# A change to a kernel

A Trainium2 kernel in Tile. Each change is traced through the code before it is run; then its result is given, and at the end why.

## The inputs

From the reference program:

~~~python
kernel_name = 'mk_macaron_d1_jaxref_r8_848dd0'
~~~

The reference program's inputs, by name, type and shape:

~~~text
L0_attn_x: float32 [8, 256, 128]
L0_attn_Wq: float32 [128, 128]
L0_attn_bq: float32 [128]
L0_attn_Wk: float32 [128, 32]
L0_attn_bk: float32 [32]
L0_attn_Wv: float32 [128, 32]
L0_attn_bv: float32 [32]
L0_attn_Wo: float32 [128, 128]
L0_attn_bo: float32 [128]
L0_ffn_Wqkv: float32 [6, 128, 3072]
L0_ffn_q_scale: float32 [6, 64]
L0_ffn_k_scale: float32 [6, 64]
L0_ffn_Wo: float32 [6, 1024, 128]
L0_ffn_ln_g: float32 [6, 128]
L0_ffn_ln_b: float32 [6, 128]
L0_ffn_W1: float32 [6, 128, 682]
L0_ffn_b1: float32 [6, 682]
L0_ffn_W2: float32 [6, 341, 128]
L0_ffn_b2: float32 [6, 128]
~~~

## The kernel

This version passes the check below. Lines that stand in the diff are not repeated here, as marked.

~~~python
# ... lines 1 to 3 stand in the diff
import concourse.tile as tile
from concourse import mybir
from concourse._compat import with_exitstack
F32 = mybir.dt.float32
F32R = mybir.dt.float32r
BF16 = mybir.dt.bfloat16
AF = mybir.ActivationFunctionType
ALU = mybir.AluOpType
AX = mybir.AxisListType
PSUM = bass.MemoryType.PSUM
B, T, D = 8, 256, 128
H, DH, W = 16, 64, 32
DEPTH = 6
DI = 341
NEG = -1e30
EPS = 1e-5
def _constants():
    f = np.float32
    half = np.arange(0, DH, 2, dtype=f)
    inv = (f(1.0) / np.power(f(10000.0), half / f(DH))).astype(f)
    t = np.arange(T, dtype=f)
    fr = (t[:, None] * inv[None, :]).astype(f)
    base = ((half + f(0.4 * DH)) / f(1.4 * DH)).astype(f)
    power = ((t - f(T // 2)) / f(W // 2)).astype(f)
    sc = np.power(base[None, :], power[:, None]).astype(f)
    iv = (f(1.0) / sc).astype(f)
    cos, sin = np.cos(fr).astype(f), np.sin(fr).astype(f)
    two = lambda a: np.concatenate([a, a], -1)
    sg = lambda a: np.concatenate([-a, a], -1)
    rope = np.stack([two(cos * sc), sg(sin * sc), two(cos * iv), sg(sin * iv)])
    rope = rope.reshape(4, 2, 128, DH).transpose(2, 0, 1, 3)
    fg = np.exp(-(np.arange(0, 8, 2, dtype=f) / f(8)) * np.log(f(10000.0))).astype(f)
    an = (t[:, None] * fg[None, :]).astype(f)
    cg, sn = np.cos(an).astype(f), np.sin(an).astype(f)
    c8 = np.repeat(cg, 2, axis=1)
    s8 = np.stack([-sn, sn], -1).reshape(T, 8)
    rg = np.stack([c8, s8]).reshape(2, 2, 128, 8).transpose(2, 0, 1, 3)
    r = np.arange(128) % W
    w = np.arange(128) // W
    key = np.arange(W)
    prev = np.where(key[None, :] >= r[:, None], 0.0, NEG)
    own = np.where(key[None, :] <= r[:, None], 0.0, NEG)
    m1 = np.concatenate([prev, own], 1)
    m0 = m1.copy()
    m0[w == 0, :W] = NEG
    lm = np.stack([m0, m1], 1)
    i = np.arange(128)
    ca = np.where(i[None, :] <= i[:, None], 0.0, NEG)
    cm = np.concatenate([np.zeros((128, 128)), ca], 1)
    cent = np.eye(128) - 1.0 / 128
    mean = np.full((128, 128), 1.0 / 128)
    return {
        "c_rope": np.ascontiguousarray(rope.reshape(128, -1), f),
        "c_rg": np.ascontiguousarray(rg.reshape(128, -1), f),
        "c_lm": np.ascontiguousarray(lm.reshape(128, -1), f),
        "c_cm": np.ascontiguousarray(cm, f),
        "c_id": np.eye(128, dtype=f),
# ... lines 61 to 84 stand in the diff
    mean = load_const("c_mean", 128)
    rope = load_const("c_rope", 4 * 2 * DH).rearrange("p (k t d) -> p k t d", k=4, t=2)
    rg = load_const("c_rg", 32).rearrange("p (k t d) -> p k t d", k=2, t=2)
    identb = const.tile([128, 128], BF16, name="identb")
# ... lines 89 to 291 stand in the diff
                            mm(orow[:, 128:256].rearrange("p (w r) -> p w r", w=4), v1, Dd[:, 5:9, dc], start=True, stop=False)
                        elif step == 1:
                            mm(orow[:, 128:160], v0, Dd[:, 4, dc], start=False, stop=True)
# ... lines 295 to 391 stand in the diff
                for e in range(2):
# ... lines 393 to 402 stand in the diff
                    V.tensor_copy(Q3[:, :, s, :], hf[:, 0:16, :])
                V.tensor_copy(Q3[:, :, 2, :], lf[:, 0:16, :])
                for j in range(4):
# ... lines 406 to 425 stand in the diff
                            gi = gb * per + i
# ... lines 427 to 447 stand in the diff
                            for kt in range(t + 1):
# ... lines 449 to 479 stand in the diff
def kernel(**inputs):
    import concourse.bacc as bacc
    from concourse.bass_utils import run_bass_kernel_spmd
    nc = bacc.Bacc("TRN2", target_bir_lowering=False, num_devices=1)
    arrays = {n: np.ascontiguousarray(inputs[n]) for n in _INS}
# ... lines 485 to 491 stand in the diff
~~~

## The check

Each version is built for the chip and then run in the instruction-level simulator with its race detector on. The run must end, and the outputs must be finite and agree with the reference within bounds. A version can fail by a data race, a semaphore race, a deadlock, NaN or inf, wrong values, a read of memory that it has not written, or a refusal by the build. The simulator fills memory that was never written with NaN and refuses most reads of bytes that still belong to an earlier tile. Tile gives a tile its slot at its first write; tiles of one tag take their slots in the order in which the code first writes them, while other ready work may be reordered; a deadlock over slots is found when the kernel is built.

## Change 1, to the kernel above

~~~diff
--- before.py
+++ after.py
@@ -1,3 +1,4 @@
+import heapq
 from contextlib import ExitStack
 import numpy as np
 import concourse.bass as bass
@@ -61,24 +62,48 @@
         "c_cent": np.ascontiguousarray(cent, f),
         "c_mean": np.ascontiguousarray(mean, f),
     }
+CFG = dict(order=0, big=3, gen=2, pw=7, wst=2, t1=4, t2=1, sq=1, QT=2, KT=2, Vt=4, e=1, p=2, PT=2, D=2, OT=2, fb=1, xs=2, wo=1, tab=2, na=0, P=16.0, tF=48.0, tL=235.0, dL=3.0, tO=48.0, tG=118.0,
+           K=dict(xs=-3.0, pjA=0.0, V0=1.3, pjB=1.95, V1=5.0, t1A=1.5, t2A=2.6, t1B=3.75, t2B=4.9, ssA=6.0, ssB=7.2, nA=8.3, nB=9.6, norm=10.1,
+                  T=19.25, S=24.35, max=28.0, sub=29.1, exp=30.4, den=31.6, Pn=32.9, tr=40.4, dma=41.7, hhA=53.65, hhB=55.0, Wo=59.8, X=61.5),
+           F=dict(cent=14.3, var=29.6, xn=33.0, gate=45.6, act=61.6, w2=77.8, res=80.3))
+class InOrder:
+    def __init__(self, tc, engine):
+        self.tc, self.engine, self.last = tc, engine, None
+    def __getattr__(self, name):
+        call = getattr(self.engine, name)
+        def issue(*args, **kw):
+            r = call(*args, **kw)
+            if self.last is not None:
+                info = mybir.DependencyInfo(mybir.DependencyClass.NoSync, mybir.DependencyReason.DATA)
+                self.tc.add_manual_dep(r.ins, self.last, info, reason="issue order")
+            self.last = r.ins.name
+            return r
+        return issue
 @with_exitstack
 def body(ctx: ExitStack, tc: tile.TileContext, out: bass.AP, a: dict, plan=None):
     nc = tc.nc
+    C = CFG
+    K = C["K"]
     pool = lambda name, bufs, **kw: ctx.enter_context(tc.tile_pool(name=name, bufs=bufs, **kw))
     const = pool("const", 1)
-    p1 = pool("p1", 1)
-    p2 = pool("p2", 2)
-    p3 = pool("p3", 3)
-    pw = pool("pw", 8)
-    ps_pj = pool("ps_pj", 2, space=PSUM)
-    ps_tr = pool("ps_tr", 1, space=PSUM)
-    ps_s = pool("ps_s", 2, space=PSUM)
-    ps_ms = pool("ps_ms", 3, space=PSUM)
-    mm = nc.tensor.matmul
-    V, S, G = nc.vector, nc.scalar, nc.gpsimd
+    sb = pool("sb", 2)
+    dram = pool("dram", 1, space=bass.MemoryType.DRAM)
+    ps_b = pool("ps_b", C["big"], space=PSUM)
+    ps_g = pool("ps_g", C["gen"], space=PSUM)
+    if C["order"]:
+        V, S, G, PE, SP = (InOrder(tc, e) for e in (nc.vector, nc.scalar, nc.gpsimd, nc.tensor, nc.sync))
+    else:
+        V, S, G, PE, SP = nc.vector, nc.scalar, nc.gpsimd, nc.tensor, nc.sync
+    mm = PE.matmul
+    def tl(shape, tag, bufs, dt=F32):
+        return sb.tile(shape, dt, tag=tag, name=tag, bufs=bufs)
+    def gen():
+        return ps_g.tile([128, 512], F32, tag="gen", name="gen")
+    def big():
+        return ps_b.tile([128, 1024], F32, tag="big", name="big")
     def load_const(name, cols):
         t = const.tile([128, cols], F32, name=name)
-        nc.sync.dma_start(t, a[name])
+        SP.dma_start(t, a[name])
         return t
     ident = load_const("c_id", 128)
     cent = load_const("c_cent", 128)
@@ -89,203 +114,252 @@
     V.tensor_copy(identb, ident)
     lmask = const.tile([128, 2, 64], BF16, name="lmask")
     cmask = const.tile([128, 256], BF16, name="cmask")
-    mst = p1.tile([128, 256], F32, tag="mst", name="mst")
-    nc.sync.dma_start(mst[:, 0:128], a["c_lm"])
+    mst = tl([128, 512], "sq", C["sq"])
+    SP.dma_start(mst[:, 0:128], a["c_lm"])
+    SP.dma_start(mst[:, 128:384], a["c_cm"])
     V.tensor_copy(lmask.rearrange("p t k -> p (t k)"), mst[:, 0:128])
-    mst = p1.tile([128, 256], F32, tag="mst", name="mst2")
-    nc.sync.dma_start(mst, a["c_cm"])
-    V.tensor_copy(cmask, mst)
+    V.tensor_copy(cmask, mst[:, 128:384])
     epsc = const.tile([128, 1], F32, name="epsc")
     V.memset(epsc, EPS)
-    XR = const.tile([128, B, T], F32, name="XR")
+    XRd = dram.tile([128, B, T], F32, name="XRd")
     X = const.tile([128, B, T + 1], F32, name="X")
     G.memset(X, 0.0)
     Ds = []
-    for i in range(3):
+    for i in range(C["D"]):
         d = const.tile([128, 9, 256], F32, name=f"D{i}")
         G.memset(d, 0.0)
         Ds.append(d)
     def split(hi, lo, src):
         S.copy(hi, src)
-        V.tensor_tensor(lo, src, hi.bitcast(F32), ALU.subtract)
+        G.tensor_tensor(lo, src, hi.bitcast(F32), ALU.subtract)
     def mm3(ps, lh, ll, rh, rl):
         mm(ps, lh, rh, start=True, stop=False)
         mm(ps, lh, rl, start=False, stop=False)
         mm(ps, ll, rh, start=False, stop=True)
-    def layernorm(src, n):
-        pc = ps_ms.tile([128, 512], F32, tag="ms", name="ln_c")
-        mm(pc[:, :n], cent, src, start=True, stop=True)
-        sq = p1.tile([128, n], F32, tag="ln_sq", name="ln_sq")
-        S.activation(sq, pc[:, :n], AF.Square)
-        mm(pc[:, n : 2 * n], mean, sq, start=True, stop=True)
-        var = pc[:, n : 2 * n]
-        r0 = p1.tile([128, n], F32, tag="ln_r", name="ln_r")
+    def ln_centre(src, n):
+        pc = gen()[:, :n]
+        mm(pc, cent, src, start=True, stop=True)
+        xc = tl([128, n], "ln_c", C["fb"])
+        S.copy(xc, pc)
+        sq = tl([128, n], "ln_s", C["fb"])
+        S.activation(sq, pc, AF.Square)
+        return xc, sq
+    def ln_scale(sq, n):
+        var = gen()[:, :n]
+        mm(var, mean, sq, start=True, stop=True)
+        r0 = tl([128, n], "ln_r", C["fb"])
         S.activation(r0, var, AF.Ln, bias=epsc)
         S.activation(r0, r0, AF.Exp, scale=-0.5)
-        t = p1.tile([128, n], F32, tag="ln_t", name="ln_t")
+        t = tl([128, n], "ln_s", C["fb"])
         V.scalar_tensor_tensor(t, var, EPS, r0, ALU.add, ALU.mult)
         G.tensor_tensor(t, t, r0, ALU.mult)
         V.scalar_tensor_tensor(t, t, 3.0, r0, ALU.subtract, ALU.mult)
-        return pc[:, :n], t
+        return t
+    def layernorm(src, n):
+        xc, sq = ln_centre(src, n)
+        return xc, ln_scale(sq, n)
     def load_qkv(l, blk):
-        st = p2.tile([128, 512], F32, tag="wst", name=f"wst{l}_{blk}")
-        nc.sync.dma_start(st, a["L0_ffn_Wqkv"][l, :, blk * 512 : (blk + 1) * 512])
-        wh = pw.tile([128, 512], F32R, tag="wh", name=f"wh{l}_{blk}")
-        wl = pw.tile([128, 512], F32R, tag="wl", name=f"wl{l}_{blk}")
-        G.tensor_copy(wh, st)
+        st = tl([128, 512], "wst", C["wst"])
+        SP.dma_start(st, a["L0_ffn_Wqkv"][l, :, blk * 512 : (blk + 1) * 512])
+        wh = tl([128, 512], "wh", C["pw"], F32R)
+        wl = tl([128, 512], "wl", C["pw"], F32R)
+        G.tensor_scalar(wh, st, 1.0, None, ALU.mult)
         G.tensor_tensor(wl, st, wh.bitcast(F32), ALU.subtract)
         return wh, wl
-    def load_small(l):
-        L = {}
-        wo = p2.tile([128, 8, 128], F32, tag="wo", name=f"wo{l}")
-        nc.sync.dma_start(wo, a["L0_ffn_Wo"][l].rearrange("(c p) d -> p c d", p=128))
-        L["wo"] = wo
-        w2 = p2.tile([128, 3, 128], F32, tag="w2", name=f"w2{l}")
+    def load_wo(l):
+        wo = tl([128, 8, 128], "wo", C["wo"])
+        SP.dma_start(wo, a["L0_ffn_Wo"][l].rearrange("(c p) d -> p c d", p=128))
+        layers[l]["wo"] = wo
+    def load_ffn(l):
+        L = layers[l]
+        w2 = tl([128, 3, 128], "w2", 1)
         G.memset(w2[64:128, 2, :], 0.0)
-        nc.sync.dma_start(w2[:, 0:2, :], a["L0_ffn_W2"][l, 0:256].rearrange("(c p) d -> p c d", p=128))
-        nc.sync.dma_start(w2[0:85, 2, :], a["L0_ffn_W2"][l, 256:341])
+        SP.dma_start(w2[:, 0:2, :], a["L0_ffn_W2"][l, 0:256].rearrange("(c p) d -> p c d", p=128))
+        SP.dma_start(w2[0:85, 2, :], a["L0_ffn_W2"][l, 256:341])
         L["w2"] = w2
-        w1 = p1.tile([128, 2, 384], F32, tag="w1s", name=f"w1s{l}")
+        w1 = tl([128, 2, 384], "w1s", 1)
         G.memset(w1[:, :, DI:384], 0.0)
-        nc.sync.dma_start(w1[:, :, 0:DI], a["L0_ffn_W1"][l].rearrange("p (g f) -> p g f", g=2))
-        cols = p2.tile([128, 10], F32, tag="cols", name=f"cols{l}")
+        SP.dma_start(w1[:, :, 0:DI], a["L0_ffn_W1"][l].rearrange("p (g f) -> p g f", g=2))
+        cols = tl([128, 10], "cols", 2)
         G.memset(cols, 0.0)
         for g in range(2):
             for c in range(3):
                 n = 128 if c < 2 else 85
                 o = g * DI + c * 128
-                nc.sync.dma_start(cols[0:n, 3 * g + c : 3 * g + c + 1], a["L0_ffn_b1"][l, o : o + n].rearrange("(p o) -> p o", o=1))
+                SP.dma_start(cols[0:n, 3 * g + c : 3 * g + c + 1], a["L0_ffn_b1"][l, o : o + n].rearrange("(p o) -> p o", o=1))
         for i, nm in enumerate(("L0_ffn_ln_g", "L0_ffn_ln_b", "L0_ffn_b2")):
-            nc.sync.dma_start(cols[:, 6 + i : 7 + i], a[nm][l].rearrange("(p o) -> p o", o=1))
+            SP.dma_start(cols[:, 6 + i : 7 + i], a[nm][l].rearrange("(p o) -> p o", o=1))
         L["cols"] = cols
-        pb = ps_ms.tile([128, 512], F32, tag="ms", name=f"pb{l}")
+        pb = gen()
         for i in range(6):
             mm(pb[:, i : i + 1], w1[:, i // 3, (i % 3) * 128 : (i % 3 + 1) * 128], cols[:, 7:8], start=True, stop=True)
-        b1 = p2.tile([128, 6], F32, tag="b1", name=f"b1{l}")
+        b1 = tl([128, 6], "b1", 2)
         V.tensor_tensor(b1, pb[:, 0:6], cols[:, 0:6], ALU.add)
         L["b1"] = b1
         w1f = w1.rearrange("p g f -> p (g f)")
         G.tensor_scalar(w1f, w1f, cols[:, 6:7], -0.5, ALU.mult, ALU.mult)
-        w1h = p2.tile([128, 6, 128], F32R, tag="w1h", name=f"w1h{l}")
-        w1l = p2.tile([128, 6, 128], F32R, tag="w1l", name=f"w1l{l}")
+        w1h = tl([128, 6, 128], "w1h", 1, F32R)
+        w1l = tl([128, 6, 128], "w1l", 1, F32R)
         w1hf = w1h.rearrange("p c f -> p (c f)")
-        G.tensor_copy(w1hf, w1f)
+        G.tensor_scalar(w1hf, w1f, 1.0, None, ALU.mult)
         G.tensor_tensor(w1l.rearrange("p c f -> p (c f)"), w1f, w1hf.bitcast(F32), ALU.subtract)
         L["w1"] = (w1h, w1l)
-        sb = p1.tile([128, 4, DH], F32, tag="scb", name=f"scb{l}")
+    def load_tab(l):
+        layers[l] = L = {}
+        sc = tl([128, 4, DH], "scb", 1)
         for i, nm in enumerate(("L0_ffn_q_scale", "L0_ffn_k_scale")):
             row = a[nm][l].rearrange("(o d) -> o d", o=1)
-            nc.sync.dma_start(sb[:, 2 * i, :], row.broadcast_to([128, DH]))
-            nc.sync.dma_start(sb[:, 2 * i + 1, 0:32], row[:, 32:64].broadcast_to([128, 32]))
-            nc.sync.dma_start(sb[:, 2 * i + 1, 32:64], row[:, 0:32].broadcast_to([128, 32]))
-        tb = p2.tile([128, 4, 2, DH], F32, tag="tab", name=f"tab{l}")
+            SP.dma_start(sc[:, 2 * i, :], row.broadcast_to([128, DH]))
+            SP.dma_start(sc[:, 2 * i + 1, 0:32], row[:, 32:64].broadcast_to([128, 32]))
+            SP.dma_start(sc[:, 2 * i + 1, 32:64], row[:, 0:32].broadcast_to([128, 32]))
+        tb = tl([128, 2, 2, 2, DH], "tab", C["tab"])
         for t in range(2):
-            G.tensor_tensor(tb[:, :, t, :], rope[:, :, t, :], sb, ALU.mult)
+            for cs in range(2):
+                G.tensor_tensor(tb[:, t, cs], rope[:, cs::2, t, :], sc[:, cs::2, :], ALU.mult)
         L["tab"] = tb
-        return L
     dcount = [0]
-    def attn_unit(l, b, o, L, xs):
-        xh, xl = xs
+    def attn_chain(u):
+        l, b, o = u["l"], u["b"], u["o"]
+        L = layers[l]
+        if o == 0:
+            yield K["xs"]
+            xh = tl([128, T], "xh", C["xs"], F32R)
+            xl = tl([128, T], "xl", C["xs"], F32R)
+            split(xh, xl, X[:, b, 0:T])
+            xs[b] = (xh, xl)
         tb = L["tab"]
-        QT = p2.tile([128, 4, T], F32, tag="QT", name="QT")
-        KT = p2.tile([128, 4, T], F32, tag="KT", name="KT")
-        Vt = p2.tile([128, 2, 512], F32, tag="Vt", name="Vt")
+        ss = tl([128, 2, 16], "ss", 2)
+        raw = []
+        for t, (tm, tv) in enumerate(((K["pjA"], K["V0"]), (K["pjB"], K["V1"]))):
+            tok = slice(t * 128, (t + 1) * 128)
+            yield tm
+            xh, xl = xs[b]
+            ps = big()
+            for kd in range(2):
+                wh, wl = L["qkv"][kd * 2 + o]
+                mm3(ps[:, kd * 512 : kd * 512 + 512], xh[:, tok], xl[:, tok], wh, wl)
+            yield K["t1" + "AB"[t]]
+            sq = tl([128, 1024], "sq", C["sq"])
+            S.activation(sq, ps, AF.Square)
+            t1 = tl([128, 1024], "t1", C["t1"])
+            t2 = tl([128, 1024], "t2", C["t2"])
+            V.tensor_tensor(t1.rearrange("p (k h d) -> p k h d", k=2, h=8), ps.rearrange("p (k h d) -> p k h d", k=2, h=8),
+                            tb[:, t, 0].rearrange("p k (o d) -> p k o d", o=1).broadcast_to([128, 2, 8, DH]), ALU.mult)
+            yield K["t2" + "AB"[t]]
+            t2v = t2.rearrange("p (k h y d) -> p k h y d", k=2, h=8, y=2)
+            psv = ps.rearrange("p (k h y d) -> p k h y d", k=2, h=8, y=2)
+            sv = tb[:, t, 1].rearrange("p k (o y d) -> p k o y d", o=1, y=2).broadcast_to([128, 2, 8, 2, 32])
+            V.tensor_tensor(t2v, psv[:, :, :, ::-1, :], sv, ALU.mult)
+            yield K["ss" + "AB"[t]]
+            V.tensor_reduce(ss[:, t, :], sq.rearrange("p (h d) -> p h d", h=16), AX.X, ALU.add)
+            G.tensor_tensor(t1, t1, t2, ALU.add)
+            raw.append(t1)
+        yield K["nA"]
+        ssf = ss.rearrange("p t h -> p (t h)")
+        V.tensor_scalar(ssf, ssf, 1e-24, None, ALU.max)
+        r0 = tl([128, 32], "r0", 2)
+        S.activation(r0, ssf, AF.Ln)
+        S.activation(r0, r0, AF.Exp, scale=-0.5)
+        yield K["nB"]
+        V.tensor_tensor(ssf, ssf, r0, ALU.mult)
+        V.tensor_tensor(ssf, ssf, r0, ALU.mult)
+        V.tensor_scalar(ssf, ssf, -0.5, 1.5, ALU.mult, ALU.add)
+        V.tensor_tensor(r0, r0, ssf, ALU.mult)
+        for t in range(2):
+            yield K["norm"] + 1.9 * t
+            t1v = raw[t].rearrange("p (h d) -> p h d", h=16)
+            rn = r0[:, t * 16 : t * 16 + 16].rearrange("p (h o) -> p h o", o=1)
+            G.tensor_tensor(t1v, t1v, rn.broadcast_to([128, 16, DH]), ALU.mult)
+        c0 = K["T"]
+        QT = tl([128, 4, T], "QT", C["QT"])
+        KT = tl([128, 4, T], "KT", C["KT"])
         for t in range(2):
             tok = slice(t * 128, (t + 1) * 128)
-            raw = []
-            ss = p3.tile([128, 16], F32, tag="ss", name="ss")
-            for kd in range(2):
-                wh, wl = L["qkv"][kd * 2 + o]
-                ps = ps_pj.tile([128, 512], F32, tag="pj", name="pj")
-                mm3(ps, xh[:, tok], xl[:, tok], wh, wl)
-                sq = p2.tile([128, 512], F32, tag="sq", name="sq")
-                S.activation(sq, ps, AF.Square)
-                V.tensor_reduce(ss[:, kd * 8 : kd * 8 + 8], sq.rearrange("p (h d) -> p h d", h=8), AX.X, ALU.add)
-                t1 = p3.tile([128, 512], F32, tag="t1", name="t1")
-                t2 = p2.tile([128, 512], F32, tag="t2", name="t2")
-                psv = ps.rearrange("p (h d) -> p h d", h=8)
-                t2v = t2.rearrange("p (h d) -> p h d", h=8)
-                ct = tb[:, 2 * kd : 2 * kd + 1, t, :]
-                st = tb[:, 2 * kd + 1 : 2 * kd + 2, t, :]
-                V.tensor_tensor(t1.rearrange("p (h d) -> p h d", h=8), psv, ct.broadcast_to([128, 8, DH]), ALU.mult)
-                V.tensor_tensor(t2v[:, :, 0:32], psv[:, :, 32:64], st[:, :, 0:32].broadcast_to([128, 8, 32]), ALU.mult)
-                V.tensor_tensor(t2v[:, :, 32:64], psv[:, :, 0:32], st[:, :, 32:64].broadcast_to([128, 8, 32]), ALU.mult)
-                G.tensor_tensor(t1, t1, t2, ALU.add)
-                raw.append(t1)
-            V.tensor_scalar(ss, ss, 1e-24, None, ALU.max)
-            r0 = p3.tile([128, 16], F32, tag="r0", name="r0")
-            S.activation(r0, ss, AF.Ln)
-            S.activation(r0, r0, AF.Exp, scale=-0.5)
-            V.tensor_tensor(ss, ss, r0, ALU.mult)
-            V.tensor_tensor(ss, ss, r0, ALU.mult)
-            V.tensor_scalar(ss, ss, -0.5, 1.5, ALU.mult, ALU.add)
-            V.tensor_tensor(r0, r0, ss, ALU.mult)
             for kd, dst in ((0, QT), (1, KT)):
-                t1 = raw[kd]
-                t1v = t1.rearrange("p (h d) -> p h d", h=8)
-                rn = r0[:, kd * 8 : kd * 8 + 8].rearrange("p (h o) -> p h o", o=1)
-                G.tensor_tensor(t1v, t1v, rn.broadcast_to([128, 8, DH]), ALU.mult)
-                pt = ps_tr.tile([128, 512], F32, tag="tr", name="pt")
+                yield c0
+                c0 += 0.44
+                pt = gen()
                 for c in range(4):
-                    nc.tensor.transpose(pt[:, c * 128 : (c + 1) * 128], t1[:, c * 128 : (c + 1) * 128], ident)
+                    PE.transpose(pt[:, c * 128 : (c + 1) * 128], raw[t][:, kd * 512 + c * 128 : kd * 512 + (c + 1) * 128], ident)
                 S.copy(dst[:, :, tok], pt.rearrange("p (c t) -> p c t", c=4))
-            wh, wl = L["qkv"][4 + o]
-            ps = ps_pj.tile([128, 512], F32, tag="pj", name="pjv")
-            mm3(ps, xh[:, tok], xl[:, tok], wh, wl)
-            S.copy(Vt[:, t, :], ps)
-        PT = p2.tile([128, 2, 2, 2, 4, 32], F32, tag="PT", name="PT")
-        for par in range(2):
-            ps = ps_s.tile([128, 512], F32, tag="s", name="s")
+        s0 = K["S"]
+        yield s0
+        ps = big()
+        for y in range(2):
+            yield s0 + 1.7 * y
+            pb = ps[:, y * 512 : y * 512 + 512]
             for t in range(2):
-                mm(ps[:, t * 256 : (t + 1) * 256].rearrange("p (h k) -> p h k", h=4), identb,
+                mm(pb[:, t * 256 : (t + 1) * 256].rearrange("p (h k) -> p h k", h=4), identb,
                    lmask[:, t : t + 1, :].broadcast_to([128, 4, 64]), start=(t == 0), stop=False)
-            rows = slice(par * 64, par * 64 + 64)
+            rows = slice(y * 64, y * 64 + 64)
             for t in range(2):
                 for hp in range(4):
                     for w in range(4):
                         q0 = t * 128 + w * 32
-                        c0 = t * 256 + hp * 64
-                        n = 64
-                        if q0 == 0:
-                            n = 32
-                        mm(ps[w * 32 : w * 32 + 32, c0 + 64 - n : c0 + 64], QT[rows, hp, q0 : q0 + 32],
+                        k0 = t * 256 + hp * 64
+                        n = 32 if q0 == 0 else 64
+                        mm(pb[w * 32 : w * 32 + 32, k0 + 64 - n : k0 + 64], QT[rows, hp, q0 : q0 + 32],
                            KT[rows, hp, q0 + 32 - n : q0 + 32], start=False, stop=(t == 1 and hp == 3))
-            psv = ps.rearrange("p (c k) -> p c k", k=64)
-            m = p3.tile([128, 8, 1], F32, tag="mx", name="mx")
-            V.tensor_reduce(m.rearrange("p c o -> p (c o)"), psv, AX.X, ALU.max)
-            e = p2.tile([128, 8, 64], F32, tag="e", name="e")
-            V.tensor_tensor(e, psv, m.broadcast_to([128, 8, 64]), ALU.subtract)
-            p = p3.tile([128, 8, 64], F32, tag="p", name="p")
-            S.activation(p, e, AF.Exp, scale=8.0)
-            den = p3.tile([128, 8, 1], F32, tag="den", name="den")
-            V.tensor_reduce(den.rearrange("p c o -> p (c o)"), p, AX.X, ALU.add)
-            V.reciprocal(den, den)
-            G.tensor_tensor(p, p, den.broadcast_to([128, 8, 64]), ALU.mult)
-            for t in range(2):
-                V.transpose(PT[:, :, t, par, :, :].rearrange("p a h r -> p h a r"),
-                            p[:, t * 4 : t * 4 + 4, :].rearrange("p h (a k) -> p h a k", a=2))
+        yield K["max"]
+        psv = ps.rearrange("p (c k) -> p c k", k=64)
+        m = tl([128, 16, 1], "mx", 2)
+        V.tensor_reduce(m.rearrange("p c o -> p (c o)"), psv, AX.X, ALU.max)
+        p = tl([128, 16, 64], "p", C["p"])
+        den = tl([128, 16, 1], "den", 2)
+        na = C["na"]
+        yield K["sub"]
+        if na:
+            nm = tl([128, 16, 1], "nm", 2)
+            V.tensor_scalar(nm, m, -8.0, None, ALU.mult)
+            for i in range(na):
+                S.activation(p[:, i, :], psv[:, i, :], AF.Exp, scale=8.0, bias=nm[:, i, :], accum_out=den[:, i, :])
+        if na < 16:
+            n = 16 - na
+            e = tl([128, 16, 64], "e", C["e"])
+            V.tensor_tensor(e[:, na:], psv[:, na:], m[:, na:].broadcast_to([128, n, 64]), ALU.subtract)
+            yield K["exp"]
+            S.activation(p[:, na:], e[:, na:], AF.Exp, scale=8.0)
+            yield K["den"]
+            V.tensor_reduce(den[:, na:].rearrange("p c o -> p (c o)"), p[:, na:], AX.X, ALU.add)
+        else:
+            yield K["den"]
+        V.reciprocal(den, den)
+        yield K["Pn"]
+        G.tensor_tensor(p, p, den.broadcast_to([128, 16, 64]), ALU.mult)
+        yield K["tr"]
+        PT = tl([128, 2, 2, 2, 4, 32], "PT", C["PT"])
+        for y in range(2):
+            V.transpose(PT[:, :, y].rearrange("p a t h r -> p (t h) a r"),
+                        p[:, y * 8 : y * 8 + 8, :].rearrange("p c (a k) -> p c a k", a=2))
+        yield K["dma"]
         Dd = Ds[dcount[0] % len(Ds)]
         dcount[0] += 1
-        PTf = PT.rearrange("p a t y h r -> p a t (y h r)")
+        PTf = PT.rearrange("p a y t h r -> p a y t (h r)")
+        Dv = Dd.rearrange("p w (y z) -> p y w z", y=2)
         for w in range(4):
             r = slice(w * 32, w * 32 + 32)
-            d4 = Dd[r, w : w + 6 : 5, :]
-            nc.sync.dma_start(d4, PTf[r, 1, :, :])
+            for y in range(2):
+                SP.dma_start(Dv[r, y, w : w + 6 : 5, :], PTf[r, 1, y])
             if w:
                 q = slice(w * 32 - 32, w * 32)
-                nc.sync.dma_start(Dd[q, w : w + 6 : 5, :], PTf[r, 0, :, :])
+                for y in range(2):
+                    SP.dma_start(Dv[q, y, w : w + 6 : 5, :], PTf[r, 0, y])
             else:
-                nc.sync.dma_start(Dd[96:128, 4, :], PTf[r, 0, 1, :])
-        OT = p2.tile([128, 4, T], F32, tag="OT", name="OT")
+                SP.dma_start(Dv[96:128, :, 4, :], PTf[r, 0, :, 1, :])
+        OT = None
         for hh in range(2):
-            po = ps_ms.tile([128, 512], F32, tag="ms", name="po")
+            yield K["hh" + "AB"[hh]]
+            if OT is None:
+                Vt = u["Vt"]
+                OT = tl([128, 4, T], "OT", C["OT"])
+            po = gen()
             for i in range(2):
                 hp = hh * 2 + i
                 for step in range(3):
-                    for par in range(2):
-                        h = hp * 2 + par
-                        orow = po[par * 64 : par * 64 + 64, i * 256 : i * 256 + 256]
-                        dc = slice(par * 128 + hp * 32, par * 128 + hp * 32 + 32)
+                    for y in range(2):
+                        h = hp * 2 + y
+                        orow = po[y * 64 : y * 64 + 64, i * 256 : i * 256 + 256]
+                        dc = slice(y * 128 + hp * 32, y * 128 + hp * 32 + 32)
                         v0 = Vt[:, 0, h * 64 : h * 64 + 64]
                         v1 = Vt[:, 1, h * 64 : h * 64 + 64]
                         if step == 0:
@@ -295,97 +369,165 @@
                         else:
                             mm(orow[:, 0:128].rearrange("p (w r) -> p w r", w=4), v0, Dd[:, 0:4, dc], start=True, stop=True)
             S.copy(OT[:, hh * 2 : hh * 2 + 2, :].rearrange("p c t -> p (c t)"), po)
-        py = ps_ms.tile([128, 512], F32, tag="ms", name="py")
+        yield K["Wo"]
+        py = gen()
         for hp in range(4):
             mm(py[:, :T], L["wo"][:, o * 4 + hp, :], OT[:, hp, :], start=(hp == 0), stop=(hp == 3))
+        yield K["X"]
         V.tensor_tensor(X[0:64, b, 0:T], X[0:64, b, 0:T], py[0:64, :T], ALU.add)
         V.tensor_tensor(X[64:128, b, 1 : T + 1], X[64:128, b, 1 : T + 1], py[64:128, :T], ALU.add)
-    def ffn_unit(l, b, L):
-        src = X[:, b, 0:T]
-        pc, r = layernorm(src, T)
-        xn = p1.tile([128, T], F32, tag="xn", name="xn")
-        V.tensor_tensor(xn, pc, r, ALU.mult)
-        xh = p1.tile([128, T], F32R, tag="fxh", name="fxh")
-        xl = p1.tile([128, T], F32R, tag="fxl", name="fxl")
+    def v_chain(u):
+        l, b, o = u["l"], u["b"], u["o"]
+        yield K["V0"]
+        Vt = u["Vt"] = tl([128, 2, 512], "Vt", C["Vt"])
+        for t in range(2):
+            if t:
+                yield K["V1"]
+            xh, xl = xs[b]
+            wh, wl = layers[l]["qkv"][4 + o]
+            pv = gen()
+            mm3(pv, xh[:, t * 128 : t * 128 + 128], xl[:, t * 128 : t * 128 + 128], wh, wl)
+            S.copy(Vt[:, t, :], pv)
+    def ffn_chain(l, b):
+        P = C["P"]
+        L = layers[l]
+        n = 2 * T
+        F = C["F"]
+        yield F["cent"]
+        xc, sq = ln_centre(X[:, b : b + 2, 0:T], n)
+        yield F["var"]
+        r = ln_scale(sq, n)
+        yield F["xn"]
+        xn = tl([128, n], "ln_r", C["fb"])
+        G.tensor_tensor(xn, xc, r, ALU.mult)
+        xh = tl([128, n], "fxh", C["fb"], F32R)
+        xl = tl([128, n], "fxl", C["fb"], F32R)
         split(xh, xl, xn)
+        yield F["gate"]
         w1h, w1l = L["w1"]
         b1 = L["b1"]
-        g = p1.tile([128, 3, T], F32, tag="g", name="g")
-        h = p2.tile([128, 3, T], F32, tag="h", name="h")
-        pg = ps_ms.tile([128, 512], F32, tag="ms", name="pg")
-        pm = ps_ms.tile([128, 512], F32, tag="ms", name="pm")
-        pa = ps_ms.tile([128, 512], F32, tag="ms", name="pa")
-        gate = [pg[:, 0:T], pg[:, T : 2 * T], pm[:, 0:T]]
-        act = [pm[:, T : 2 * T], pa[:, 0:T], pa[:, T : 2 * T]]
+        g = tl([128, 3, n], "g", C["fb"])
+        h = tl([128, 3, n], "h", C["fb"])
+        gb = big()
+        gate = [gb[:, 0:512], gb[:, 512:1024], gen()]
         for c in range(3):
-            mm3(gate[c], w1h[:, 3 + c, :], w1l[:, 3 + c, :], xh, xl)
+            mm(gate[c], w1h[:, 3 + c, :], xh, start=True, stop=False)
+            mm(gate[c], w1h[:, 3 + c, :], xl, start=False, stop=False)
         for c in range(3):
-            mm3(act[c], w1h[:, c, :], w1l[:, c, :], xh, xl)
+            mm(gate[c], w1l[:, 3 + c, :], xh, start=False, stop=True)
         for c in range(3):
-            S.activation(g[:, c, :], gate[c], AF.Gelu, bias=b1[:, 3 + c : 4 + c])
+            lastg = S.activation(g[:, c, :], gate[c], AF.Gelu, bias=b1[:, 3 + c : 4 + c])
+        pre = S.preload_act_table_set("natural_log_exp_and_others")
+        if not C["order"]:
+            tc.add_manual_dep(pre.ins, lastg.ins.name, mybir.DependencyInfo(mybir.DependencyClass.NoSync, mybir.DependencyReason.DATA), reason="table set after gelu")
         for c in range(3):
-            V.scalar_tensor_tensor(h[:, c, :], act[c], b1[:, c : c + 1], g[:, c, :], ALU.add, ALU.mult)
-        py = ps_ms.tile([128, 512], F32, tag="ms", name="fy")
+            yield F["act"] + c * 0.8
+            act = gen()
+            mm3(act, w1h[:, c, :], w1l[:, c, :], xh, xl)
+            V.scalar_tensor_tensor(h[:, c, :], act, b1[:, c : c + 1], g[:, c, :], ALU.add, ALU.mult)
+        yield F["w2"]
+        py = gen()
         for c in range(3):
-            mm(py[:, :T], L["w2"][:, c, :], h[:, c, :], start=(c == 0), stop=(c == 2))
+            mm(py, L["w2"][:, c, :], h[:, c, :], start=(c == 0), stop=(c == 2))
+        yield F["res"]
         b2 = L["cols"][:, 8:9]
-        V.scalar_tensor_tensor(X[0:64, b, 0:T], py[0:64, :T], b2[0:64], X[0:64, b, 0:T], ALU.add, ALU.add)
-        V.scalar_tensor_tensor(X[64:128, b, 1 : T + 1], py[64:128, :T], b2[64:128], X[64:128, b, 1 : T + 1], ALU.add, ALU.add)
+        pyv = py.rearrange("p (b t) -> p b t", b=2)
+        for r0, sh in ((0, 0), (64, 1)):
+            xv = X[r0 : r0 + 64, b : b + 2, sh : sh + T]
+            V.scalar_tensor_tensor(xv, pyv[r0 : r0 + 64], b2[r0 : r0 + 64], xv, ALU.add, ALU.add)
+    def run(chains):
+        heap = []
+        for i, (t, g) in enumerate(chains):
+            heap.append((t, i, t, g))
+        heapq.heapify(heap)
+        while heap:
+            _, i, t, g = heapq.heappop(heap)
+            try:
+                heapq.heappush(heap, (t + next(g), i, t, g))
+            except StopIteration:
+                pass
+    layers = {}
+    xs = {}
     def ffn_block(depth):
-        for b in range(B):
-            pc, r = layernorm(XR[:, b, :], T)
-            V.scalar_tensor_tensor(X[0:64, b, 0:T], pc[0:64], -0.5, r[0:64], ALU.mult, ALU.mult)
-            V.scalar_tensor_tensor(X[64:128, b, 1 : T + 1], pc[64:128], -0.5, r[64:128], ALU.mult, ALU.mult)
-        for l in range(depth):
-            L = load_small(l)
-            L["qkv"] = [load_qkv(l, k) for k in range(6)]
-            for b in range(B):
-                xh = p2.tile([128, T], F32R, tag="xh", name="xh")
-                xl = p2.tile([128, T], F32R, tag="xl", name="xl")
-                split(xh, xl, X[:, b, 0:T])
-                for o in range(2):
-                    attn_unit(l, b, o, L, (xh, xl))
-                ffn_unit(l, b, L)
-        for b in range(B):
-            V.scalar_tensor_tensor(XR[0:64, b, :], X[0:64, b, 0:T], 0.5, XR[0:64, b, :], ALU.mult, ALU.add)
-            V.scalar_tensor_tensor(XR[64:128, b, :], X[64:128, b, 1 : T + 1], 0.5, XR[64:128, b, :], ALU.mult, ALU.add)
+        for b in range(0, B, 2):
+            xr = tl([128, 2 * T], "fxh", C["fb"])
+            SP.dma_start(xr.rearrange("p (b t) -> p b t", b=2), XRd[:, b : b + 2, :])
+            pc, r = layernorm(xr, 2 * T)
+            pcv = pc.rearrange("p (b t) -> p b t", b=2)
+            rv = r.rearrange("p (b t) -> p b t", b=2)
+            for r0, sh in ((0, 0), (64, 1)):
+                q = slice(r0, r0 + 64)
+                V.scalar_tensor_tensor(X[q, b : b + 2, sh : sh + T], pcv[q], -0.5, rv[q], ALU.mult, ALU.mult)
+        P = C["P"]
+        def load(l, step):
+            load_tab(l)
+            layers[l]["qkv"] = [None] * 6
+            for i, k in enumerate((0, 2, 4, 1, 3, 5)):
+                yield step * (i + 1)
+                layers[l]["qkv"][k] = load_qkv(l, k)
+        def late(l):
+            yield C["tO"]
+            load_wo(l)
+            yield C["tG"]
+            load_ffn(l)
+        units = [dict(l=l, b=b, o=o) for l in range(depth) for b in range(B) for o in range(2)]
+        chains = [(-9.0, load(0, 0.1))]
+        for i, u in enumerate(units):
+            chains.append((i * P, attn_chain(u)))
+            chains.append((i * P, v_chain(u)))
+            if i % 4 == 3:
+                chains.append((i * P + C["tF"], ffn_chain(u["l"], u["b"] - 1)))
+            if i % 16 == 0:
+                chains.append((i * P, late(u["l"])))
+            if i % 16 == 0 and u["l"] + 1 < depth:
+                chains.append((i * P + C["tL"], load(u["l"] + 1, C["dL"])))
+        run(chains)
+        for b in range(0, B, 2):
+            xr = tl([128, 2, T], "fxh", C["fb"])
+            SP.dma_start(xr, XRd[:, b : b + 2, :])
+            for r0, sh in ((0, 0), (64, 1)):
+                q = slice(r0, r0 + 64)
+                V.scalar_tensor_tensor(xr[q], X[q, b : b + 2, sh : sh + T], 0.5, xr[q], ALU.mult, ALU.add)
+            SP.dma_start(XRd[:, b : b + 2, :], xr)
     def gqa_block():
-        wst = p2.tile([128, 192], F32, tag="xin", name="gw")
-        bst = p1.tile([128, 192], F32, tag="fxh", name="gb")
+        wst = tl([128, 192], "xin", 2, F32)
+        bst = tl([128, 192], "fxh", C["fb"], F32)
         for nm, o, n in (("q", 0, 128), ("k", 128, 32), ("v", 160, 32)):
-            nc.sync.dma_start(wst[:, o : o + n], a["L0_attn_W" + nm])
-            nc.sync.dma_start(bst[:, o : o + n], a["L0_attn_b" + nm].rearrange("(o d) -> o d", o=1).broadcast_to([128, n]))
-        wo = p1.tile([128, 128], F32, tag="gwo", name="gwo")
-        nc.sync.dma_start(wo, a["L0_attn_Wo"])
-        bo = p1.tile([128, 1], F32, tag="gbo", name="gbo")
-        nc.sync.dma_start(bo, a["L0_attn_bo"].rearrange("(p o) -> p o", o=1))
-        wh = p1.tile([128, 192], F32R, tag="g", name="gwh")
-        wl = p1.tile([128, 192], F32R, tag="gwl", name="gwl")
+            SP.dma_start(wst[:, o : o + n], a["L0_attn_W" + nm])
+            SP.dma_start(bst[:, o : o + n], a["L0_attn_b" + nm].rearrange("(o d) -> o d", o=1).broadcast_to([128, n]))
+        wo = tl([128, 128], "gwo", 1, F32)
+        SP.dma_start(wo, a["L0_attn_Wo"])
+        bo = tl([128, 1], "gbo", 1, F32)
+        SP.dma_start(bo, a["L0_attn_bo"].rearrange("(p o) -> p o", o=1))
+        wh = tl([128, 192], "g", C["fb"], F32R)
+        wl = tl([128, 192], "gwl", 1, F32R)
         split(wh, wl, wst)
-        Q3 = pw.tile([128, 16, 4, 8], F32, tag="wh", name="Q3")
-        K3 = pw.tile([128, 4, 4, 4, 8], F32, tag="wh", name="K3")
-        Vx = p2.tile([128, 2, 4, 128], F32, tag="PT", name="Vx")
+        Q3 = tl([128, 16, 4, 8], "wh", C["pw"], F32)
+        K3 = tl([128, 4, 4, 4, 8], "wh", C["pw"], F32)
+        Vx = tl([128, 2, 4, 128], "PT", C["PT"], F32)
         for tt in (Q3, K3, Vx):
             G.memset(tt, 0.0)
         isq = float(1.0 / np.sqrt(np.float32(8)))
         for b in range(B):
-            pc, r = layernorm(XR[:, b, :], T)
-            xn = p1.tile([128, T], F32, tag="xn", name="gxn")
+            xr = tl([128, T], "h", C["fb"])
+            SP.dma_start(xr, XRd[:, b, :])
+            pc, r = layernorm(xr, T)
+            xn = tl([128, T], "ln_r", C["fb"], F32)
             V.scalar_tensor_tensor(xn, pc, -0.5, r, ALU.mult, ALU.mult)
-            xh = p2.tile([128, T], F32R, tag="xh", name="gxh")
-            xl = p2.tile([128, T], F32R, tag="xl", name="gxl")
+            xh = tl([128, T], "xh", C["xs"], F32R)
+            xl = tl([128, T], "xl", C["xs"], F32R)
             split(xh, xl, xn)
-            QT = p2.tile([128, 4, T], F32R, tag="QT", name="gQT")
-            KT = p2.tile([128, 4, T], F32R, tag="KT", name="gKT")
+            QT = tl([128, 4, T], "QT", C["QT"], F32R)
+            KT = tl([128, 4, T], "KT", C["KT"], F32R)
             for t in range(2):
                 tok = slice(t * 128, (t + 1) * 128)
-                ps = ps_pj.tile([128, 512], F32, tag="pj", name="gpj")
+                ps = gen()
                 mm3(ps[:, :192], xh[:, tok], xl[:, tok], wh, wl)
-                qkv = p2.tile([128, 192], F32, tag="gq", name="gq")
+                qkv = tl([128, 192], "gq", 2, F32)
                 V.tensor_tensor(qkv, ps[:, :192], bst, ALU.add)
                 qk = qkv[:, 0:160].rearrange("p (h i e) -> p h i e", h=20, e=2)
-                t1 = p1.tile([128, 20, 4, 2], F32, tag="gt1", name="gt1")
-                t2 = p1.tile([128, 20, 4, 2], F32, tag="gt2", name="gt2")
+                t1 = tl([128, 20, 4, 2], "gt1", 1, F32)
+                t2 = tl([128, 20, 4, 2], "gt2", 1, F32)
                 cg = rg[:, 0:1, t, :].broadcast_to([128, 20, 8])
                 sg = rg[:, 1:2, t, :].rearrange("p o (i e) -> p o i e", e=2)
                 V.tensor_tensor(t1.rearrange("p h i e -> p h (i e)"), qkv[:, 0:160].rearrange("p (h d) -> p h d", h=20), cg, ALU.mult)
@@ -393,10 +535,10 @@
                     V.tensor_tensor(t2[:, :, :, e], qk[:, :, :, 1 - e], sg[:, :, :, e].broadcast_to([128, 20, 4]), ALU.mult)
                 t1f = t1.rearrange("p h i e -> p h (i e)")
                 V.tensor_tensor(t1f, t1f, t2.rearrange("p h i e -> p h (i e)"), ALU.add)
-                hh = p1.tile([128, 20, 8], F32R, tag="ghh", name="ghh")
+                hh = tl([128, 20, 8], "ghh", 1, F32R)
                 V.tensor_copy(hh, t1f)
                 hf = hh.bitcast(F32)
-                ll = p1.tile([128, 20, 8], F32R, tag="gll", name="gll")
+                ll = tl([128, 20, 8], "gll", 1, F32R)
                 V.tensor_tensor(ll, t1f, hf, ALU.subtract)
                 lf = ll.bitcast(F32)
                 for s in range(2):
@@ -406,20 +548,20 @@
                     for s, z in ((0, hf), (1, lf), (2, hf)):
                         V.tensor_copy(K3[:, :, j, s, :], z[:, 16:20, :])
                 for src, dst in ((Q3.rearrange("p h s d -> p (h s d)"), QT), (K3.rearrange("p g j s d -> p (g j s d)"), KT)):
-                    pt = ps_tr.tile([128, 512], F32, tag="tr", name="gpt")
+                    pt = gen()
                     for c in range(4):
-                        nc.tensor.transpose(pt[:, c * 128 : (c + 1) * 128], src[:, c * 128 : (c + 1) * 128], ident)
+                        PE.transpose(pt[:, c * 128 : (c + 1) * 128], src[:, c * 128 : (c + 1) * 128], ident)
                     S.copy(dst[:, :, tok], pt.rearrange("p (c t) -> p c t", c=4))
                 for j in range(4):
                     V.tensor_copy(Vx[:, t, :, j * 40 : j * 40 + 8], qkv[:, 160:192].rearrange("p (g d) -> p g d", g=4))
-            po = ps_ms.tile([128, 512], F32, tag="ms", name="gpo")
+            po = big()
             for t in range(2):
                 n = 128 * (t + 1)
                 per = 512 // n
                 for j in range(4):
                     rows = slice(j * 32, j * 32 + 32)
                     for gb in range(4 // per):
-                        ps = ps_s.tile([128, 512], F32, tag="s", name="gs")
+                        ps = gen()
                         cmv = cmask[:, 256 - n : 256].rearrange("p (o k) -> p o k", o=1)
                         mm(ps.rearrange("p (h k) -> p h k", h=per), identb, cmv.broadcast_to([128, per, n]), start=True, stop=False)
                         for i in range(per):
@@ -427,21 +569,21 @@
                             mm(ps[:, i * n : (i + 1) * n], QT[rows, gi, t * 128 : t * 128 + 128], KT[rows, gi, 0:n],
                                start=False, stop=(i == per - 1))
                         psv = ps.rearrange("p (c k) -> p c k", k=n)
-                        m = p3.tile([128, per, 1], F32, tag="mx", name="gm")
+                        m = tl([128, per, 1], "mx", 2, F32)
                         V.tensor_reduce(m.rearrange("p c o -> p (c o)"), psv, AX.X, ALU.max)
-                        e = p2.tile([128, per, n], F32, tag="e", name="ge")
+                        e = tl([128, per, n], "e", C["e"], F32)
                         V.tensor_tensor(e, psv, m.broadcast_to([128, per, n]), ALU.subtract)
-                        p = p3.tile([128, per, n], F32, tag="p", name="gp")
+                        p = tl([128, per, n], "p", C["p"], F32)
                         S.activation(p, e, AF.Exp, scale=isq)
-                        den = p3.tile([128, per, 1], F32, tag="den", name="gd")
+                        den = tl([128, per, 1], "den", 2, F32)
                         V.tensor_reduce(den.rearrange("p c o -> p (c o)"), p, AX.X, ALU.add)
                         V.reciprocal(den, den)
                         G.tensor_tensor(p, p, den.broadcast_to([128, per, n]), ALU.mult)
                         pf = p.rearrange("p c k -> p (c k)")
-                        pt = ps_tr.tile([128, 512], F32, tag="tr", name="gpt2")
+                        pt = gen()
                         for c in range(4):
-                            nc.tensor.transpose(pt[:, c * 128 : (c + 1) * 128], pf[:, c * 128 : (c + 1) * 128], ident)
-                        PT = p3.tile([128, 512], F32, tag="t1", name="gPT")
+                            PE.transpose(pt[:, c * 128 : (c + 1) * 128], pf[:, c * 128 : (c + 1) * 128], ident)
+                        PT = tl([128, 512], "t1", C["t1"], F32)
                         S.copy(PT, pt)
                         for i in range(per):
                             gi = gb * per + i
@@ -449,31 +591,36 @@
                                 mm(po[gi * 32 : gi * 32 + 32, t * 128 : t * 128 + 128], Vx[:, kt, gi, j * 32 : j * 32 + 32],
                                    PT[:, i * n + kt * 128 : i * n + kt * 128 + 128],
                                    start=(j == 0 and kt == 0), stop=(j == 3 and kt == t))
-            OT = p1.tile([128, T], F32, tag="ln_sq", name="gOT")
+            OT = tl([128, T], "ln_s", C["fb"], F32)
             S.copy(OT, po[:, :T])
-            py = ps_ms.tile([128, 512], F32, tag="ms", name="gpy")
+            py = gen()
             mm(py[:, :T], wo, OT, start=True, stop=True)
-            V.scalar_tensor_tensor(XR[:, b, :], py[:, :T], bo, XR[:, b, :], ALU.add, ALU.add)
+            V.scalar_tensor_tensor(xr, py[:, :T], bo, xr, ALU.add, ALU.add)
+            SP.dma_start(XRd[:, b, :], xr)
     xin = a["L0_attn_x"].rearrange("b (t p) d -> p b t d", p=128)
     for b in range(B):
-        st = p2.tile([128, 2, 128], F32, tag="xin", name="xin")
-        nc.sync.dma_start(st, xin[:, b])
-        pt = ps_tr.tile([128, 512], F32, tag="tr", name="xt")
+        st = tl([128, 2, 128], "xin", 2)
+        SP.dma_start(st, xin[:, b])
+        pt = gen()
         for t in range(2):
-            nc.tensor.transpose(pt[:, t * 128 : (t + 1) * 128], st[:, t, :], ident)
-        S.copy(XR[:, b, :], pt[:, :T])
+            PE.transpose(pt[:, t * 128 : (t + 1) * 128], st[:, t, :], ident)
+        st = tl([128, T], "xin", 2)
+        S.copy(st, pt[:, :T])
+        SP.dma_start(XRd[:, b, :], st)
     for step in (plan or ("f6", "g", "f6")):
         if step == "g":
             gqa_block()
         else:
             ffn_block(int(step[1:]))
     for b in range(B):
-        pt = ps_tr.tile([128, 512], F32, tag="tr", name="ot")
+        st = tl([128, T], "xin", 2)
+        SP.dma_start(st, XRd[:, b, :])
+        pt = gen()
         for t in range(2):
-            nc.tensor.transpose(pt[:, t * 128 : (t + 1) * 128], XR[:, b, t * 128 : (t + 1) * 128], ident)
-        st = p2.tile([128, 2, 128], F32, tag="xin", name="xout")
+            PE.transpose(pt[:, t * 128 : (t + 1) * 128], st[:, t * 128 : (t + 1) * 128], ident)
+        st = tl([128, 2, 128], "xin", 2)
         S.copy(st.rearrange("p t d -> p (t d)"), pt[:, :T])
-        nc.sync.dma_start(out[b].rearrange("(t p) d -> p t d", p=128), st)
+        SP.dma_start(out[b].rearrange("(t p) d -> p t d", p=128), st)
 _INS = ["L0_attn_x", "L0_attn_Wq", "L0_attn_bq", "L0_attn_Wk", "L0_attn_bk", "L0_attn_Wv", "L0_attn_bv", "L0_attn_Wo",
         "L0_attn_bo", "L0_ffn_Wqkv", "L0_ffn_q_scale", "L0_ffn_k_scale", "L0_ffn_Wo", "L0_ffn_ln_g", "L0_ffn_ln_b",
         "L0_ffn_W1", "L0_ffn_b1", "L0_ffn_W2", "L0_ffn_b2"]
@@ -485,7 +632,7 @@
     arrays.update(_constants())
     aps = {n: nc.dram_tensor(n, v.shape, mybir.dt.from_np(v.dtype), kind="ExternalInput").ap() for n, v in arrays.items()}
     out = nc.dram_tensor("out", (B, T, D), F32, kind="ExternalOutput").ap()
-    with tile.TileContext(nc) as tc:
+    with tile.TileContext(nc, schedule_with_timeline_sim=True) as tc:
         body(tc, out, aps)
     r = run_bass_kernel_spmd(nc, [arrays], core_ids=[0])
     return r.results[0]["out"]
~~~

### Trace

1. Hunks in order.
- `heapq`, `CFG` and `InOrder` are added. `order=0` keeps plain engines.
- Pools: `sb` with a `bufs` count per tag, a DRAM pool, `ps_b` with 3 × [128,1024] and `ps_g` with 2 × [128,512].
- Masks are staged in one `sq` slot. `XR` moves to DRAM tile `XRd`. `Ds` goes from 3 to 2.
- Layernorm copies `pc` to SBUF, and `split` subtracts on G.
- Loads are separated: tab, qkv, wo and ffn.
- Attention becomes generators `attn_chain` and `v_chain`, with 1024-wide projections. `ffn_chain` handles two batches.
- `run` merges the chains by time.
- GQA, input and output go through `XRd` and the new tags. The context gets `schedule_with_timeline_sim=True`.

2. PSUM. A big tile is 4096 bytes, so 3 × 2 = 6 banks; gen takes 2 × 1. The total is exactly 8. Each `mm3` writes `ps[:, kd*512 : kd*512+512]`, which is one bank. Scores use `pb = ps[:, y*512 : y*512+512]`: y=0 reads rows 0:64 into one bank, y=1 reads rows 64:128 into the other, so the two row tiles never share a bank. `start=(t == 0)` on the mask clears each bank in all four quadrants; t=1 writes other columns with clear bits and overwrites. That is the rule on the Trainium skill's PSUM page.

3. SBUF bytes per partition.
- const: 1536 (three matrices) + 2048 + 128 + 256 + 256 + 512 + 32 + 8224 (`X`) + 18432 (`Ds`) = 31424.
- weights: wst 4096, wh and wl 28672, wo 4096, w2 1536, w1s 3072, w1h and w1l 6144, scb 1024, tab 4096, cols and b1 about 192: 52928.
- attention: sq 4096, xh and xl 4096, t1 16384, t2 4096, QT and KT 16384, Vt 16384, p 8192, e 4096, PT 8192, OT 8192, small tiles 768: 90880.
- ffn: ln_c, ln_s, ln_r, fxh, fxl 10240, g and h 12288: 22528.
- rest: xin 2048 and GQA about 5400: 7448.
Sum: about 205200. The SBUF page gives about 208 KiB usable, 212992, so it fits with over 7 KiB left.

4. Does `run` emit a reader before its producer? A chain is sequential; an offset lower than the last is popped at once. After `ssA`=6.0 the generator yields `pjB`=1.95, so projection B is emitted at 6.0, not 1.95. With `sq=1`, the first `sq` is therefore reduced before the second is written. `xs`=-3 makes `xh` at the base time. `v_chain` reads `xs[b]` at 1.3. The o=1 unit has base +16 and finds the same pair. Batch b+2 takes that slot at +64, after the reads at +22.

5. Loads. `load(0, 0.1)` starts at -9 and finishes before 0. Layer l+1: `load_tab` at 235 creates `layers[l+1]`; unit 16 reads it at 256. qkv blocks come at 238, 241, ..., 253. With seven wh slots the first new tile takes the spare one. The next need blocks 0 and 2 (last read about 230), then 4 (229), then 1 and 3 (unit 15 at 240+6=246, needed at 250 and 253). Each release is emitted before the matching write.

6. wo has one slot. The previous layer's last read is at -16+59.8=43.8; the new load is at 48; the first read is at 59.8. w2, w1h and w1l: the previous layer's last chain starts at -16+48=32 and uses w2 by 109.8; the load is at 118; the first chain starts at 96 and reads `L["w1"]` at 141.6. All names exist by then.

7. X order. Unit 3 updates X at 48+61.5=109.5; `ln_centre` for batches 0 and 1 is at 96+14.3=110.3, a close but correct order. The ffn result is at 176.3 and the next layer splits batch 0 at 256. For the last pair the values are 301.5, 302.3, 368.3 and 448. At depth 6 the pattern only repeats, and `run` drains the heap before the final loop.

8. Slots over time, units 16 apart. Vt is made at 1.3 and read at 55; the fifth is at 65.3, so four suffice. t1 ends near 20.6 and unit n+2 starts at 33.5. p runs 30.4 to 40.4, next write 46.4. `Ds` is filled at 41.7 and read at 55; its reuse is at 73.7. Gen tiles held over a yield: `py` 59.8 to 61.5 and the ffn `py` 77.8 to 80.3. The next chain's centre at 78.3 takes the second gen slot and frees it in its own segment. No third one is requested before 80.3. No slot cycle appears.

9. One-slot layernorm tags. `sq` in ln_s is last read by the mean matmul before `t` takes the slot. `r0` in ln_r is last read making `t`, before `xn`. `xc` holds ln_c until `xn`. In GQA `xr` holds `h`, `bst` holds `fxh` and `wh` holds `g`, none requested again inside the block. `gOT` follows the last read of `t`.

10. Rotary layout. `tb[:, t, cs]` receives `rope[:, cs::2, t, :]`, which is (0,2) cosines and (1,3) sines, matching q and k. `psv[:, :, :, ::-1, :]` swaps the 32-halves as the two removed instructions did. In ps, k and h merge (512 = 8×64), leaving three free dims; in `sv`, y and d merge, also three. One input is in PSUM, the other in SBUF, and the skill states no bar on a negative step; the DVE modes even name step -1. Whether the slicing helper accepts it lies outside the printed lines.

11. Probability layout. Column c = y*8+t*4+hp. The transpose writes `PT[:, :, y]` as (t h), a, r. `Dv[r, y, w:w+6:5]` is [32,2,128], equal to `PTf[r,1,y]`. The previous window goes to partitions q, and w=0 sends only t=1 to slot 4. The reader's `dc = y*128+hp*32` agrees. Zeros elsewhere remain from the memset.

12. Engines and memory. G now handles X, `xn`, staging tiles and `xc`, all in SBUF; the score subtract with PSUM stays on V. `XRd` is a pool tile, fully written by the input loop, and each read follows its write through tracked tile accesses. The GQA `po` writes and reads only columns 0:256. Signs: `ln_scale` still returns -2 times the inverse root, and the -0.5 stays in w1, the ffn entry and GQA.

13. Activation tables. `preload_act_table_set` is tied after `lastg`. The skill's ScalarE page says the back end places a load before each function that needs one, so an early or late preload should cost time only.

14. Forecast: no fault found. The riskiest new access is the centre's read of X at 110.3, closed by both X additions at `K["X"]`=61.5 being emitted first (109.5). What remains is builder acceptance of the reversed slice, the preload call and the fairly full SBUF. A pass is expected.

Verdict before the run: it passes the check (chance of passing: 82 in 100).

### Result

The version passed the check.

## Why change 1 passed

A near version deadlocked:

~~~text
DeadlockException: Deadlock detected!
Tile gen_2468 (needed by I-2469, InstMatmult from kernel.py::75) is waiting for a slot of tag 'gen' (without tag= or offset=, a tile's tag is its name) of pool 'ps_g' (bufs=2); all of that tag's slots are held by gen_2450, gen_2464.
If the tiles on a line above must be live at the same time, raise bufs= for their tag or give some of them another tag.
  line 635, in kernel: with tile.TileContext(nc) as tc:
~~~

From that version to this one:

~~~diff
--- before.py
+++ after.py
@@ -63,8 +63,8 @@
         "c_mean": np.ascontiguousarray(mean, f),
     }
-CFG = dict(order=1, big=3, gen=2, pw=7, wst=2, t1=5, t2=1, sq=1, QT=2, KT=2, Vt=4, e=1, p=2, PT=2, D=2, OT=2, fb=1, xs=2, wo=1, tab=2, na=0, P=16.0, tF=48.0, tL=235.0, dL=3.0, tO=48.0, tG=100.0,
+CFG = dict(order=0, big=3, gen=2, pw=7, wst=2, t1=4, t2=1, sq=1, QT=2, KT=2, Vt=4, e=1, p=2, PT=2, D=2, OT=2, fb=1, xs=2, wo=1, tab=2, na=0, P=16.0, tF=48.0, tL=235.0, dL=3.0, tO=48.0, tG=118.0,
            K=dict(xs=-3.0, pjA=0.0, V0=1.3, pjB=1.95, V1=5.0, t1A=1.5, t2A=2.6, t1B=3.75, t2B=4.9, ssA=6.0, ssB=7.2, nA=8.3, nB=9.6, norm=10.1,
-                  T=19.25, S=24.35, max=28.0, sub=29.1, exp=30.4, den=31.6, Pn=32.9, tr=40.4, dma=41.7, hhA=53.65, hhB=55.0, Wo=59.8, X=62.3),
-           F=dict(cent=14.0, var=29.6, xn=33.0, gate=45.6, act=61.6, w2=77.6, res=80.3))
+                  T=19.25, S=24.35, max=28.0, sub=29.1, exp=30.4, den=31.6, Pn=32.9, tr=40.4, dma=41.7, hhA=53.65, hhB=55.0, Wo=59.8, X=61.5),
+           F=dict(cent=14.3, var=29.6, xn=33.0, gate=45.6, act=61.6, w2=77.8, res=80.3))
 class InOrder:
     def __init__(self, tc, engine):
@@ -633,5 +633,5 @@
     aps = {n: nc.dram_tensor(n, v.shape, mybir.dt.from_np(v.dtype), kind="ExternalInput").ap() for n, v in arrays.items()}
     out = nc.dram_tensor("out", (B, T, D), F32, kind="ExternalOutput").ap()
-    with tile.TileContext(nc) as tc:
+    with tile.TileContext(nc, schedule_with_timeline_sim=True) as tc:
         body(tc, out, aps)
     r = run_bass_kernel_spmd(nc, [arrays], core_ids=[0])
~~~

The tightest place is tag `gen`, with two slots. Call an `ffn_chain` base F, from the second chain on. The attention `py` of the unit based at F-48 opens at F+11.8. The previous FFN's `py` opens at `w2` and lives until `res`, F+16.3.

Here `X=61.5` ends the attention `py` at F+13.5, before `w2=77.8` (F+13.8). The centre, `cent=14.3`, comes at F+14.3 with one slot free and X already updated.

The near version had X at F+14.3, w2 at F+13.6 and cent at F+14.0, so both slots were held when the centre asked for a third. The message fits: exactly three ids lie between gen_2464 and gen_2468, the three `w2` matmuls; gen_2450 is likely the attention `py`.

The cycle comes from the code. The X addition that frees `py` writes X, which the earlier-written centre reads, so it waits for the centre. With `order=1` the later `res` on V queues behind that addition, so the other slot stays held. Rule, from the message and the settled slot rule: a slot is freed only by its holder's last accessor. `order=0` or the timeline option alone: not run.

On a chip. No chip run of this version is shown, and a pass in the simulator leaves that open.

The trace in hindsight. The forecast was right. One clause of step 9 is false: in GQA, `xr` takes tag `h` again for every batch, so that tag is requested again inside the block. It does no harm, because the earlier batch's last access, the store to `XRd`, is written before the next request. Steps 7 and 8 decided it: 109.5 before 110.3 for X, and the FFN `py` at 77.8 to 80.3 with one slot left for the centre at 78.3. Step 8 left implicit the comparison the near version fails: on that clock the attention `py` closes at 16+61.5=77.5, only 0.3 before 77.8.

The result settles step 10's doubt about `::-1`, step 13's preload call (which leaned on the back end placing loads) and step 3's space. In step 6, `tG=118` follows the old `w2` read at 109.8. The near version's 100 precedes its read at 109.6, a second risk whose effect is not run.

To carry over. When chains are merged by time offsets, put every tile held across a yield on one common clock and count the live tiles per tag at each new request. Check also that the instruction freeing a slot does not wait, through a write after a read or a forced engine order, on the requester.
